# A change to a kernel

A Trainium2 kernel in raw Bass. Each change is traced through the code before it is run; then its result is given, and at the end why.

## The inputs

From the reference program:

~~~python
kernel_name = 'mk_xattn_seq_d4_seqx_r4_3291c4'
~~~

The reference program's inputs, by name, type and shape:

~~~text
x: float32 [16, 128, 256]
ctx_768: float32 [16, 128, 192]
mask_BxS2_if1: int32 [16, 128]
L0_xattn_ln1_g: float32 [256]
L0_xattn_ln1_b: float32 [256]
L0_xattn_a1_Wq: float32 [256, 1024]
L0_xattn_a1_Wk: float32 [256, 1024]
L0_xattn_a1_Wv: float32 [256, 1024]
L0_xattn_a1_Wo: float32 [1024, 256]
L0_xattn_a1_bo: float32 [256]
L0_xattn_ln2_g: float32 [256]
L0_xattn_ln2_b: float32 [256]
L0_xattn_a2_Wq: float32 [256, 1024]
L0_xattn_a2_Wk: float32 [192, 1024]
L0_xattn_a2_Wv: float32 [192, 1024]
L0_xattn_a2_Wo: float32 [1024, 256]
L0_xattn_a2_bo: float32 [256]
L0_xattn_ln3_g: float32 [256]
L0_xattn_ln3_b: float32 [256]
L0_xattn_ff_Wp: float32 [256, 2048]
L0_xattn_ff_bp: float32 [2048]
L0_xattn_ff_Wo: float32 [1024, 256]
L0_xattn_ff_bo: float32 [256]
L1_xattn_Wq: float32 [256, 2048]
L1_xattn_Wk: float32 [192, 2048]
L1_xattn_Wv: float32 [192, 2048]
L1_xattn_Wo: float32 [2048, 256]
L1_xattn_gamma: float32 [256]
L1_xattn_beta: float32 [256]
L2_xattn_Wq: float32 [256, 1024]
L2_xattn_Wk: float32 [192, 1024]
L2_xattn_Wv: float32 [192, 1024]
L2_xattn_Wo: float32 [1024, 256]
L2_xattn_bo: float32 [256]
L2_xattn_gamma: float32 [256]
L2_xattn_beta: float32 [256]
L3_xattn_Wq1: float32 [256, 1024]
L3_xattn_Wk1: float32 [256, 1024]
L3_xattn_Wv1: float32 [256, 1024]
L3_xattn_Wo1: float32 [1024, 256]
L3_xattn_bo1: float32 [256]
L3_xattn_Wq2: float32 [256, 1024]
L3_xattn_Wk2: float32 [192, 1024]
L3_xattn_Wv2: float32 [192, 1024]
L3_xattn_Wo2: float32 [1024, 256]
L3_xattn_bo2: float32 [256]
L3_xattn_Wp: float32 [256, 2048]
L3_xattn_bp: float32 [2048]
L3_xattn_W2: float32 [1024, 256]
L3_xattn_b2: float32 [256]
L3_xattn_g1: float32 [256]
L3_xattn_be1: float32 [256]
L3_xattn_g2: float32 [256]
L3_xattn_be2: float32 [256]
L3_xattn_g3: float32 [256]
L3_xattn_be3: float32 [256]
~~~

## The kernel

This version passes the check below. Parts that the changes do not touch are left out, as marked.

~~~python
from contextlib import ExitStack
import concourse.bass as bass
from concourse import mybir
ALU = mybir.AluOpType
ACT = mybir.ActivationFunctionType
F32 = mybir.dt.float32
F32R = mybir.dt.float32r
I32 = mybir.dt.int32
AX_X = mybir.AxisListType.X
P = 128
B = 16
D = 256
DC = 192
DB = DC - P
INNER = 1024
HD = 64
# ... lines 17 to 19 left out
D1 = 256
GROUPS = B // 2
GT = 2 * P
EPS = 1e-5
MAGIC = float(0x5F3759DF)
NEG = -1e30
CH = 1024
SELF, CROSS, FF, L1 = "self", "cross", "ff", "l1"
KIND = [SELF, CROSS, FF, L1, CROSS, SELF, CROSS, FF]
LAST = len(KIND) - 1
L1PH = KIND.index(L1)
# ... lines 31 to 44 left out
BIASES = ["L0_xattn_a1_bo", "L0_xattn_a2_bo", "L0_xattn_ff_bo", None, "L2_xattn_bo",
          "L3_xattn_bo1", "L3_xattn_bo2", "L3_xattn_b2"]
HIDDEN_BIAS = {2: "L0_xattn_ff_bp", 7: "L3_xattn_bp"}
Q_SCALE = [HD ** -0.5, HD ** -0.5, None, None, 1.0, HD ** -0.5, HD ** -0.5, None]
# ... lines 49 to 55 stand in the diff
    return sum(counts[:ph])
def attends(ph):
    return ph <= LAST and KIND[ph] in (SELF, CROSS)
LOOP = 2
def later(ph, g, left, n):
    return (ph, g + n) if left >= n else (ph + 1, n - left - 1)
def projected(ph, g, left):
    after = later(ph, g, left, 1)
    return after if attends(ph) and attends(after[0]) else None
def prepared(ph, g, left):
# ... lines 66 to 82 stand in the diff
    G_BASE.append(_n + opening_uses(_p))
    _n = G_BASE[-1] + (GROUPS - 2) * body_uses(_p, LOOP) + body_uses(_p, 1) + body_uses(_p, 0)
G_BASE.append(_n)
assert all(n % 2 == 0 for n in G_BASE)
# ... lines 87 to 90 left out
def halves_before(ph, g):
    if isinstance(g, int):
        return uses_before(ph, g) // 2
    return G_BASE[ph] // 2 + g * (body_uses(ph, LOOP) // 2)
def halves_behind(ph, g):
    return G_BASE[ph + 1] // 2 if isinstance(g, int) and g == GROUPS - 1 else halves_before(ph, g + 1)
def quads_before(ph, g):
    return GROUPS * before(QUADS, ph) + g * QUADS[ph]
# ... lines 99 to 104 left out
def build(nc, t, out):
    with ExitStack() as ctx:
        def sb(name, shape, dt=F32):
            return ctx.enter_context(nc.sbuf_tensor(name, shape, dt))
        def sem(name):
            return ctx.enter_context(nc.semaphore(name))
        X = sb("X", [P, B, D])
        XB = sb("XB", [P, 2, D])
        WAh, WAl = sb("WAh", [P, 6 * CH], F32R), sb("WAl", [P, 6 * CH], F32R)
        WBh, WBl = sb("WBh", [P, 2 * CH], F32R), sb("WBl", [P, 2 * CH], F32R)
        raw = sb("raw", [P, 8 * CH])
        big = sb("big", [P, 8 * CH])
        Oh, Ol = sb("Oh", [P, 2 * CH], F32R), sb("Ol", [P, 2 * CH], F32R)
        hTh, hTl = sb("hTh", [P, 2, GT], F32R), sb("hTl", [P, 2, GT], F32R)
# ... lines 119 to 125 left out
        bo_rows = sb("bo_rows", [P, 9, D])
        norm_cols = sb("norm_cols", [P, len(NORMS), 2, 2])
        hid_cols = sb("hid_cols", [P, 2, 16])
        negmax = sb("negmax", [P, 4, 4])
        esum = sb("esum", [P, 4, 4])
# ... lines 131 to 152 stand in the diff
        raw_o1 = big[:, 4 * CH:8 * CH].rearrange("p (c n) -> p c n", c=16)
        NA = 12 * P
        psS = [ctx.enter_context(nc.psum_tensor(f"psS{i}", [P, 512], F32)) for i in range(3)]
        psT = ctx.enter_context(nc.psum_tensor("psT", [P, 512], F32))
        psO = [ctx.enter_context(nc.psum_tensor(f"psO{i}", [P, 512], F32)) for i in range(2)]
        psG = [ctx.enter_context(nc.psum_tensor(f"psG{i}", [P, 512], F32)) for i in range(2)]
# ... lines 159 to 164 left out
        mask_loaded = sem("mask_loaded")
        stored = sem("stored")
        ident_ready = sem("ident_ready")
        k_zeroed = sem("k_zeroed")
        wa_rounded, wa_split = sem("wa_rounded"), sem("wa_split")
        wb_rounded, wb_split = sem("wb_rounded"), sem("wb_split")
        g_full = sem("g_full")
        g_drained = [sem("g_drained0"), sem("g_drained1")]
        ln_step = sem("ln_step")
        z_ready = sem("z_ready")
        x_turned = sem("x_turned")
        c_turned = sem("c_turned")
        cu_copied = sem("cu_copied")
# ... lines 178 to 184 stand in the diff
        p_ready = sem("p_ready")
        t_full = sem("t_full")
        pt_ready = sem("pt_ready")
        pv_done = sem("pv_done")
        o_rounded, o_drained = sem("o_rounded"), sem("o_drained")
# ... lines 190 to 193 left out
        gh_done, gl_done = sem("gh_done"), sem("gl_done")
        post_step = sem("post_step")
        post_done = sem("post_done")
        pre_turned, pre_q, pre_k = sem("pre_turned"), sem("pre_q"), sem("pre_k")
# ... lines 198 to 204 stand in the diff
                yield raw[:, 0:4 * CH].rearrange("p (c n) -> p c n", c=2), w[0].rearrange("(c p) n -> p c n", p=P)
                yield raw[:, 6 * CH:8 * CH].rearrange("p (c n) -> p c n", c=8), w[1].rearrange("(c p) n -> p c n", p=P)
                return
            if KIND[ph] == L1:
# ... lines 209 to 237 left out
        def product_parts(W, n):
            h, e = n % H1, n % 2
            ps = psG[n % 2]
            if n < H1:
                to = W[:, 0:2 * NA].rearrange("p (c n) -> p c n", c=2)
                of = ps[:, 0:2 * DC].rearrange("p (c n) -> p c n", c=2)
                return [(to[:, :, h * P:(h + 1) * P], of[:, :, 0:P]),
                        (to[:, :, CH + h * DB:CH + (h + 1) * DB], of[:, :, P:DC])]
            rows, at = slice(e * DB, (e + 1) * DB), 2 * NA + H1 * D + (h // 2) * D
# ... lines 247 to 256 left out
        @block.sync
        def _(sp):
            def load_weights(ph):
                for to, src in rows_of(ph):
# ... lines 261 to 284 stand in the diff
                        sp.wait_ge(g_drained[k], halves_behind(ph, g))
                    sp.dma_start(out[bass.ds(2 * g, 2), :, :].rearrange("b p n -> p b n"),
                                 X[:, bass.ds(2 * g, 2), :]).then_inc(stored, 16)
            xs = t["x"].rearrange("b p n -> p b n")
            sp.dma_start(X[:, 0:2, :], xs[:, 0:2, :]).then_inc(x_loaded, 16)
            load_weights(0)
            sp.dma_start(X[:, 2:B, :], xs[:, 2:B, :]).then_inc(x_rest_loaded, 16)
            for ph in range(len(KIND)):
                if ph < LAST and ph + 1 != L1PH + 1:
                    if KIND[ph] != L1:
                        sp.wait_ge(wa_split, wa_due(ph, A_CHUNKS[ph]))
                        sp.wait_ge(wb_split, wb_due(ph, B_CHUNKS[ph]))
                    load_weights(ph + 1)
                if ph + 1 == L1PH:
                    sp.wait_ge(g_full, uses_before(ph, 0))
                    sp.dma_start(raw_v1[:, 0, :], t["L1_xattn_Wv"][0:P, :]).then_inc(big_loaded, 16)
                    sp.dma_start(raw_v1[0:DB, 1, :], t["L1_xattn_Wv"][P:DC, :]).then_inc(big_loaded, 16)
                    sp.dma_start(raw_o1, t["L1_xattn_Wo"].rearrange("(c p) n -> p c n", p=P)).then_inc(big_loaded, 16)
                if attends(ph) and ph and not attends(ph - 1):
                    load_context(ph, 1)
                if ph == L1PH:
                    load_context(ph, 0)
# ... lines 307 to 313 stand in the diff
        def _(pool):
            pool.memset(ident[:, :], 0.0).then_inc(ident_ready, 1)
            pool.wait_ge(ident_ready, 1)
            pool.affine_select(out=ident[:, :], in_=ident[:, :], compare_op=ALU.not_equal, fill=1.0, base=0,
                               pattern=[[-1, P]], channel_multiplier=1).then_inc(ident_ready, 1)
            def low_part(ph, c):
                pool.wait_ge(wa_rounded, wa_due(ph, c + 1))
                to, off = (WAh, WAl) if stacked(ph, c) else (WAl, WAh)
                pool.tensor_tensor(to[:, chunk(c)], raw[:, chunk(c)], off[:, chunk(c)].bitcast(F32),
                                   ALU.subtract).then_inc(wa_split, 1)
            def normalise(ph, g, i):
                qb = quads_before(ph, g)
                pool.wait_ge(rsum_ready, qb + i + 1)
# ... lines 327 to 359 left out
        def _(act):
# ... lines 361 to 369 left out
            def turn_x(ph, g, first):
                use, parity = first
                for b in range(2):
                    ps = psG[(parity + b) % 2]
                    act.wait_ge(g_full, use + b + 1)
                    if KIND[ph] == L1:
                        act.activation(hTh[:, :, b * P:(b + 1) * P], ps[:, 0:GT].rearrange("p (c n) -> p c n", c=2),
                                       ACT.Copy).then_inc(x_turned, 1)
                        continue
                    for c in range(2):
                        ins = act.activation(hTh[:, c, b * P:(b + 1) * P], ps[:, c * P:(c + 1) * P], ACT.Identity,
                                             scale=norm_cols[:, ph, 0, c:c + 1], bias=norm_cols[:, ph, 1, c:c + 1])
                    ins.then_inc(x_turned, 1)
            def turn_c(ph, first):
                use, parity = first
                for b in range(2):
                    ps = psG[(parity + b) % 2]
                    act.wait_ge(g_full, use + b + 1)
                    if KIND[ph] == L1:
                        act.activation(cA[:, b * P:(b + 1) * P], ps[:, 0:P], ACT.Copy).then_inc(c_turned, 1)
                    else:
                        act.activation(cTh[:, :, b * P:(b + 1) * P], ps[:, 0:GT].rearrange("p (c n) -> p c n", c=2),
                                       ACT.Copy).then_inc(c_turned, 1)
            def exps(ph, g, i, scores):
                qb = quads_before(ph, g)
                act.wait_ge(max_ready, qb + i + 1)
                for h in range(4):
                    ins = act.activation(Pr[:, i % 4, h * P:(h + 1) * P], scores[:, h * P:(h + 1) * P], ACT.Exp,
                                         bias=negmax[:, i % 4, h:h + 1], accum_out=esum[:, i % 4, h:h + 1])
                ins.then_inc(exp_done, 1)
# ... lines 400 to 462 left out
            def mlp(ph, g, left):
                nxt, ub = prepared(ph, g, left), uses_before(ph, g)
# ... lines 465 to 471 left out
                def round_hidden(m):
                    act.wait_ge(hidden_done, gh_due(ph, g, m + 1))
                    act.activation(Oh[:, m * GT:(m + 1) * GT], Uf[:, m % 4, :], ACT.Copy).then_inc(gh_done, 1)
# ... lines 475 to 477 left out
                    round_hidden(m - 1)
                round_hidden(7)
                if nxt:
# ... lines 481 to 511 stand in the diff
                for to, of in product_parts(WAh, n):
                    ins = act.activation(to, of, ACT.Copy)
                ins.then_inc(pre_hi, 1)
            bodies = {SELF: attention, CROSS: attention, FF: mlp, L1: reassociated}
# ... lines 516 to 521 left out
            for ph in range(len(KIND)):
                if KIND[ph] == L1:
                    act.wait_ge(g_full, G_BASE[ph] - opening_uses(ph))
                    for n in range(2 * H1):
                        h, s = n % H1, n % 2
                        if n < H1:
                            act.wait_ge(pre_turned, n + 1)
                            if n >= 2:
                                act.wait_ge(pre_full, n - 1)
                            act.activation(Pr[:, 2 * s, :], psS[s][:, :], ACT.Copy).then_inc(pre_q, 1)
# ... lines 532 to 539 stand in the diff
                        if ph > 0:
                            act.wait_ge(g_full, G_BASE[ph] - opening_uses(ph))
                    act.activation(WBh[:, chunk(c)], raw[:, chunk(6 + c)], ACT.Copy).then_inc(wb_rounded, 1)
                if attends(ph) and opening_uses(ph):
                    prep = PREP_USES[KIND[ph]]
# ... lines 545 to 550 left out
        def _(dve):
            def moments_part(step, done, st, m, y, a, c, e, n):
                if n == 0:
                    dve.wait_ge(step, done)
# ... lines 555 to 571 left out
                else:
                    k, at = divmod(n - 5, 3)
# ... lines 574 to 580 left out
            NORM_PARTS = 16
            def norm_part(ph, g, n):
                done = LN_STEPS * norms_before(ph, g)
                if KIND[ph] == L1:
                    if n == 0:
                        for b in range(2):
                            dve.tensor_copy(Z[:, b:b + 1, :], X[:, bass.ds(2 * g + b, 1), :]).then_inc(z_ready, 1)
                elif n == 0:
                    for b in range(2):
                        dve.bn_stats(stats[:, b, :], X[:, bass.ds(2 * g + b, 1), :].rearrange("p b n -> p (b n)")).then_inc(ln_step, 1)
                elif n < NORM_PARTS - 1:
                    moments_part(ln_step, done + 2, stats, means[:, :], rstd, sa, sc, ve[:, :], n - 1)
                else:
                    dve.wait_ge(ln_step, done + LN_STEPS)
                    for b in range(2):
                        dve.tensor_scalar(Z[:, b:b + 1, :], X[:, bass.ds(2 * g + b, 1), :], means[:, b:b + 1], rstd[:, 3, b:b + 1],
                                          ALU.subtract, ALU.mult).then_inc(z_ready, 1)
            def normalise_tokens(ph, g):
                for n in range(NORM_PARTS):
                    norm_part(ph, g, n)
            def turn_x(ph, g, first):
                use, parity = first
                r, done = 2 * (GROUPS * ph + g), 4 * norms_before(ph, g)
                for b in range(2):
                    k = (parity + b) % 2
                    ps, cols = psG[k], slice(b * P, (b + 1) * P)
# ... lines 607 to 615 left out
                    dve.wait_ge(turn_step, done + 2 * b + 2)
                    dve.tensor_tensor(hTl[:, :, cols], hTf[:, :, cols], hTh[:, :, cols].bitcast(F32),
                                      ALU.subtract).then_inc(g_drained[k], 1)
            def turn_c(ph, g, first):
                use, parity = first
                n = 2 * context_preps_before(ph, g)
                for b in range(2):
                    k = (parity + b) % 2
                    ps, cols = psG[k], slice(b * P, (b + 1) * P)
                    dve.wait_ge(g_full, use + b + 1)
                    dve.wait_ge(c_turned, n + b + 1)
                    if KIND[ph] == L1:
                        dve.tensor_copy(cB[0:DB, b, 0, :], ps[0:DB, P:2 * P])
                        dve.tensor_copy(cB[DB:P, b, 1, :], ps[DB:P, P:2 * P]).then_inc(g_drained[k], 1)
                    else:
# ... lines 631 to 636 stand in the diff
            def score_maxima(ph, g, i):
                dve.wait_ge(s_full, quads_before(ph, g) + i + 1)
                maxima(ph, g, i, psS[i % 3][:, :].rearrange("p (h n) -> p h n", h=4))
            def reciprocals(ph, g, i):
                dve.wait_ge(exp_done, quads_before(ph, g) + i + 1)
                dve.reciprocal(rsum[:, i % 4, :], esum[:, i % 4, :]).then_inc(rsum_ready, 1)
            def drain_turned(ph, g, i):
                dve.wait_ge(t_full, quads_before(ph, g) + i + 1)
                dve.tensor_copy(PT[:, i % 2, :], psT[:, :]).then_inc(pt_ready, 1)
            def low_o(ph, g, o):
                dve.wait_ge(o_rounded, o_before(ph, g) + o + 1)
                dve.tensor_tensor(o_parts(Ol, o), psO[o % 2][:, :].rearrange("p (b n) -> p b n", b=2),
                                  o_parts(Oh, o).bitcast(F32), ALU.subtract).then_inc(o_drained, 1)
            def residual(ph, g, b, use, k, banks=psG):
                dve.wait_ge(g_full, use + 1)
# ... lines 652 to 659 left out
            def drain_k(u, use):
                dve.wait_ge(g_full, use + 1)
                for e in range(2):
                    rows = slice(e * HD, (e + 1) * HD)
# ... lines 664 to 675 left out
            def attention(ph, g, left):
                ub, proj, nxt = uses_before(ph, g), projected(ph, g, left), prepared(ph, g, left)
# ... lines 678 to 699 left out
                if proj:
                    drain_v(proj[0], 1, ub + 10)
# ... lines 702 to 707 left out
            def mlp(ph, g, left):
                nxt, ub = prepared(ph, g, left), uses_before(ph, g)
                bias = hid_cols[:, list(HIDDEN_BIAS).index(ph), :]
                own_writes(ph, g)
                for m in range(8):
                    dve.wait_ge(gelu_done, gh_due(ph, g, m + 1))
                    if m >= 4:
                        dve.wait_ge(gl_done, gh_due(ph, g, m - 3))
# ... lines 716 to 793 stand in the diff
                    ins = dve.tensor_tensor(to, of, hi.bitcast(F32), ALU.subtract)
                ins.then_inc(pre_lo, 1)
            def low_chunk(ph, c):
                dve.wait_ge(wa_rounded, wa_due(ph, c + 1))
                to, off = (WAh, WAl) if stacked(ph, c) else (WAl, WAh)
                dve.tensor_tensor(to[:, chunk(c)], raw[:, chunk(c)], off[:, chunk(c)].bitcast(F32),
                                  ALU.subtract).then_inc(wa_split, 1)
            bodies = {SELF: attention, CROSS: attention, FF: mlp, L1: reassociated}
            def zero_k():
# ... lines 803 to 808 stand in the diff
                low_chunk(0, c)
                if c == 1:
                    turn_x(0, 0, (0, 0))
            dve.wait_ge(x_rest_loaded, 16)
            for ph in range(len(KIND)):
                if KIND[ph] == L1:
                    own_writes_before_l1 = G_BASE[ph] - opening_uses(ph)
                    for k in (0, 1):
                        dve.wait_ge(g_drained[k], own_writes_before_l1 // 2)
                    normalise_tokens(ph, 0)
                    for n in range(2 * H1):
# ... lines 820 to 823 left out
                        dve.tensor_copy(Pr[:, 2 * s + 1, 0:2 * DC], psO[s][:, 0:2 * DC]).then_inc(pre_k, 1)
                        if n >= 1:
                            low_product(n - 1)
# ... lines 827 to 834 stand in the diff
                    zero_k()
                if attends(ph) and opening_uses(ph):
                    prep = PREP_USES[KIND[ph]]
                    if ph:
                        dve.wait_ge(post_done, B)
                    project(ph, G_BASE[ph] - prep - 12)
                    normalise_tokens(ph, 1)
# ... lines 842 to 846 left out
        def _(pe):
            def three(ps, lh, ll, rh, rl, start, stop):
                pe.matmul(ps, lh, rh, start=start, stop=False)
                pe.matmul(ps, lh, rl, start=False, stop=False)
                return pe.matmul(ps, ll, rh, start=False, stop=stop)
            def bank_free(ph, g, k):
                pe.wait_ge(g_drained[k % 2], halves_before(ph, g) + k // 2)
            def turn_x(ph, g, first, free):
                r = 2 * (GROUPS * ph + g)
                for b in range(2):
                    k = first + b
                    free(k)
                    pe.wait_ge(z_ready, r + b + 1)
                    for c in range(2):
                        ins = pe.transpose(psG[k % 2][:, c * P:(c + 1) * P], Z[:, b, c * P:(c + 1) * P], ident[:, :])
                    ins.then_inc(g_full, 1)
            def turn_c(ph, g, first, free):
                pe.wait_ge(context_loaded, 32 * (context_preps_before(ph, g) + 1))
                for b in range(2):
                    k = first + b
                    free(k)
                    for c in range(2):
                        ins = pe.transpose(psG[k % 2][:, c * P:(c + 1) * P], cRaw[:, b, c * P:(c + 1) * P], ident[:, :])
                    ins.then_inc(g_full, 1)
            def turn_probabilities(ph, g, i):
                qb = quads_before(ph, g)
# ... lines 873 to 912 left out
                def free(k):
                    bank_free(ph, g, k)
                def scores(i):
                    b, j = i % 2, i // 2
                    if i >= 3:
                        pe.wait_ge(exp_done, qb + i - 2)
                    for p in range(2):
                        f = 2 * j + p
                        ins = pe.matmul(psS[i % 3][:, p * GT:(p + 1) * GT], Q[:, f, b * P:(b + 1) * P],
                                        K[:, f, b, :, :].rearrange("p e n -> p (e n)"), start=True, stop=True)
                    ins.then_inc(s_full, 1)
                def weigh(i):
                    b, j = i % 2, i // 2
                    pe.wait_ge(pt_ready, qb + i + 1)
                    if b == 0 and j >= 2:
                        pe.wait_ge(o_drained, ob + j - 1)
                    for h in range(4):
                        e, at = h % 2, b * GT + (h // 2) * P
                        ins = pe.matmul(psO[j % 2][e * HD:(e + 1) * HD, at:at + P],
                                        V[:, b, (4 * j + h) * HD:(4 * j + h + 1) * HD], PT[:, i % 2, h * P:(h + 1) * P],
                                        start=True, stop=True)
                    ins.then_inc(pv_done, 1)
                def merge(b, k):
                    free(k)
                    pe.wait_ge(wb_split, wb_due(ph, B_CHUNKS[ph]))
                    pe.wait_ge(o_drained, ob + 4)
                    for f in range(PAIRS):
                        o = slice(b * CH + f * P, b * CH + (f + 1) * P)
                        w = slice(f * D, (f + 1) * D)
                        ins = three(psG[k % 2][:, 0:D], Oh[:, o], Ol[:, o], WBh[:, w], WBl[:, w], f == 0, f == PAIRS - 1)
                    ins.then_inc(g_full, 1)
# ... lines 944 to 970 left out
            def mlp(ph, g, left):
                nxt, hb = prepared(ph, g, left), halves_before(ph, g)
                def free(k):
                    bank_free(ph, g, k)
                pe.wait_ge(g_drained[1], hb)
                pe.wait_ge(wa_split, wa_due(ph, 4))
                for m in range(8):
                    if m >= 4:
                        pe.wait_ge(hidden_done, gh_due(ph, g, m - 3))
                    for part in range(2):
                        for c in range(2):
                            at = (2 * c + part) * CH + m * P
# ... lines 983 to 988 left out
                for b in range(2):
                    pe.wait_ge(g_drained[b], hb)
                    for m in range(8):
                        if b == 0:
                            pe.wait_ge(gl_done, gh_due(ph, g, m + 1))
                        o, w = slice(m * GT + b * P, m * GT + (b + 1) * P), slice(m * D, (m + 1) * D)
                        ins = three(psO[b][:, 0:D], Oh[:, o], Ol[:, o], WBh[:, w], WBl[:, w], m == 0, m == 7)
                    ins.then_inc(g_full, 1)
# ... lines 997 to 1013 stand in the diff
                                            start=False, stop=True, skip_group_check=True)
                    ins.then_inc(s_full, 1)
# ... lines 1016 to 1022 stand in the diff
                    for e in range(2):
# ... lines 1024 to 1065 stand in the diff
                    if 2 <= n < H1:
                        pe.wait_ge(pre_q, n - 1)
                    if n >= 2:
                        pe.wait_ge(pre_k, n - 1)
                    if n == H1:
                        pe.wait_ge(big_loaded, 48)
                    for d in range(2):
                        at = h * D1 + d * P
# ... lines 1074 to 1101 left out
                pe.wait_ge(raw_loaded, raw_due(L1PH))
# ... lines 1103 to 1110 left out
            for ph in range(len(KIND)):
                if KIND[ph] == L1:
                    first = (G_BASE[ph] - opening_uses(ph)) // 2
                    for k in (0, 1):
                        pe.wait_ge(g_drained[k], first)
# ... lines 1116 to 1124 stand in the diff
                    first = (G_BASE[ph] - PREP_USES[KIND[ph]] - 12) // 2
                    def free(k):
                        pe.wait_ge(g_drained[k % 2], first + k // 2)
                    free(1)
# ... lines 1129 to 1136 left out
def kernel(**inputs):
# ... lines 1138 to 1146 left out
    rows = BIASES[:L1PH] + ["L1_xattn_gamma"] + BIASES[L1PH + 1:] + ["L1_xattn_beta"]
# ... lines 1148 to 1157 left out
~~~

## The check

Each version is built for the chip and then run in the instruction-level simulator with its race detector on. The run must end, and the outputs must be finite and agree with the reference within bounds. A version can fail by a data race, a semaphore race, a deadlock, NaN or inf, wrong values, a read of memory that it has not written, or a refusal by the build. The simulator fills memory that was never written with NaN and refuses most reads of bytes that still belong to an earlier tile.

## Change 1, to the kernel above

~~~diff
--- before.py
+++ after.py
@@ -49,7 +49,7 @@
 V_SCALE = [1.0, 1.0, None, None, HD ** -0.5, 1.0, 1.0, None]
 QUADS = [{SELF: 8, CROSS: 8, FF: 0, L1: 4}[k] for k in KIND]
 O_USES = [{SELF: 4, CROSS: 4, FF: 0, L1: 4}[k] for k in KIND]
-PREP_USES = {SELF: 2, CROSS: 4, FF: 2, L1: 4}
+PREP_USES = {SELF: 2, CROSS: 4, FF: 2, L1: 2}
 A_CHUNKS = [{SELF: 6, CROSS: 6, FF: 4, L1: 0}[k] for k in KIND]
 B_CHUNKS = [{SELF: 2, CROSS: 2, FF: 2, L1: 0}[k] for k in KIND]
 def before(counts, ph):
@@ -66,17 +66,26 @@
     if attends(ph):
         after = later(ph, g, left, 2)
         return after if attends(after[0]) or left == 1 else None
+    if KIND[ph] == L1:
+        return (ph, g + 2) if left >= 2 else None
     after = later(ph, g, left, 1)
     return None if after[0] in (L1PH, LAST + 1) and left == 0 else after
 def prep_uses(group):
     return PREP_USES[KIND[group[0]]] if group else 0
+def l1_order(left):
+    if left == 0:
+        return ["M0", "M1"]
+    order = ["T0", "T1", "T2", "M0", "T3", "C0", "C1", "M1", "T4", "T5"]
+    return order + ["X0", "X1"] if left >= 2 else order
 def body_uses(ph, left):
-    main = {SELF: 2, CROSS: 2, FF: 2, L1: 8}[KIND[ph]]
+    if KIND[ph] == L1:
+        return len(l1_order(left))
+    main = 2
     return main + 12 * bool(projected(ph, 0, left)) + prep_uses(prepared(ph, 0, left))
 def opening_uses(ph):
     if attends(ph) and not (ph and attends(ph - 1)):
         return 12 + PREP_USES[KIND[ph]] + (PREP_USES[KIND[ph]] if ph == 0 else 0)
-    return PREP_USES[L1] if KIND[ph] == L1 else 0
+    return 12 if KIND[ph] == L1 else 0
 G_BASE = []
 _n = 0
 for _p in range(LAST + 1):
@@ -131,22 +140,23 @@
         rsum = sb("rsum", [P, 4, 4])
         stats, means, ve = sb("stats", [P, 2, 6]), sb("means", [P, 2]), sb("ve", [P, 2])
         sa, sc, rstd = sb("sa", [P, 3, 2]), sb("sc", [P, 2, 2]), sb("rstd", [P, 4, 2])
-        pstats, pmeans, pve = sb("pstats", [P, 1, 6]), sb("pmeans", [P, 1]), sb("pve", [P, 1])
-        psa, psc, prstd = sb("psa", [P, 3, 1]), sb("psc", [P, 2, 1]), sb("prstd", [P, 4, 1])
+        pstats, pmeans, pve = sb("pstats", [P, 2, 6]), sb("pmeans", [P, 2]), sb("pve", [P, 2])
+        psa, psc, prstd = sb("psa", [P, 3, 2]), sb("psc", [P, 2, 2]), sb("prstd", [P, 4, 2])
         Q = big[:, 0:2 * CH].rearrange("p (f n) -> p f n", f=PAIRS)
         K = big[:, 2 * CH:6 * CH].rearrange("p (f b e n) -> p f b e n", f=PAIRS, b=2, e=2)
         V = big[:, 6 * CH:8 * CH].rearrange("p (b n) -> p b n", b=2)
         GE, Uf = Pr[:, :, 0:GT], Pr[:, :, GT:2 * GT]
         TT = big[:, 0:12 * GT].rearrange("p (m n) -> p m n", m=12)
-        Sm = big[:, 12 * GT:16 * GT].rearrange("p (s h n) -> p s h n", s=2, h=4)
-        cA = big[:, 16 * GT:17 * GT]
-        cB = big[:, 17 * GT:19 * GT].rearrange("p (b e n) -> p b e n", b=2, e=2)
-        cU = big[:, 19 * GT:21 * GT].rearrange("p (b n) -> p b n", b=2)
-        maskb = big[:, 21 * GT:22 * GT].rearrange("p (b n) -> p b n", b=2)
-        maski = big[:, 22 * GT:23 * GT].bitcast(I32)
-        R1 = big[:, 23 * GT:24 * GT]
-        R2 = big[:, 24 * GT:25 * GT]
-        R3 = big[:, 25 * GT:26 * GT]
+        cA = big[:, 12 * GT:13 * GT]
+        cB = big[:, 13 * GT:15 * GT].rearrange("p (b e n) -> p b e n", b=2, e=2)
+        cU = big[:, 15 * GT:17 * GT].rearrange("p (b n) -> p b n", b=2)
+        R1 = big[:, 17 * GT:19 * GT].rearrange("p (b n) -> p b n", b=2)
+        R2 = big[:, 19 * GT:21 * GT].rearrange("p (b n) -> p b n", b=2)
+        R3 = big[:, 21 * GT:23 * GT].rearrange("p (b n) -> p b n", b=2)
+        mask_row = big[0:1, 24 * GT:24 * GT + B * P].bitcast(I32)
+        mask_added = WBh[0:1, 12 * P:12 * P + GT]
+        ones_row = sb("ones_row", [1, P], F32R)
+        U_hi, U_lo = (Oh, WBh), (Ol, WBl)
         raw_q1 = raw[:, 0:4 * CH].rearrange("p (c n) -> p c n", c=2)
         raw_k1 = raw[:, 4 * CH:8 * CH].rearrange("p (c n) -> p c n", c=2)
         raw_v1 = big[:, 0:4 * CH].rearrange("p (c n) -> p c n", c=2)
@@ -178,7 +188,7 @@
         turn_step = sem("turn_step")
         s_full = sem("s_full")
         max_ready = sem("max_ready")
-        mask_added = sem("mask_added")
+        ones_ready = sem("ones_ready")
         mask_ready = sem("mask_ready")
         exp_done = sem("exp_done")
         rsum_ready = sem("rsum_ready")
@@ -198,7 +208,7 @@
         pre_full, pre_hi, pre_lo = sem("pre_full"), sem("pre_hi"), sem("pre_lo")
         MOMENT_STEPS = 9 + 9
         LN_STEPS = 2 + MOMENT_STEPS
-        POST_STEPS = 1 + MOMENT_STEPS + 2
+        POST_STEPS = 2 + MOMENT_STEPS + 4
         def rows_of(ph):
             w = [t[n] for n in WEIGHTS[ph]]
             if KIND[ph] == FF:
@@ -261,24 +271,20 @@
                     sp.dma_start(to, src).then_inc(raw_loaded, 16)
             def load_context(ph, g):
                 n = context_preps_before(ph, g)
+                src = t["ctx_768"][bass.ds(2 * g, 2), :, :].rearrange("b p n -> p b n")
                 if ph > 1 or not isinstance(g, int) or g > 0:
                     sp.wait_ge(c_turned, 2 * n)
                 if ph == L1PH and not (isinstance(g, int) and g == 0):
                     sp.wait_ge(cu_copied, g)
                 if ph == L1PH + 1 and isinstance(g, int) and g == 0:
                     sp.wait_ge(cu_copied, GROUPS)
-                src = t["ctx_768"][bass.ds(2 * g, 2), :, :].rearrange("b p n -> p b n")
                 sp.dma_start(cRaw[:, :, 0:DC], src).then_inc(context_loaded, 16)
                 sp.dma_start(cRaw[:, :, DC:2 * P], src[:, :, P:DC]).then_inc(context_loaded, 16)
-            def load_mask(g):
-                rows = t["mask_BxS2_if1"][bass.ds(2 * g, 2), :].rearrange("b n -> (b n)")
-                sp.dma_start(maski, rows.partition_broadcast(P)).then_inc(mask_loaded, 16)
             def body(ph, g, left):
+                nxt = prepared(ph, g, left)
                 if KIND[ph] == L1 and left:
-                    sp.wait_ge(mask_ready, g + 1)
-                    load_mask(g + 1)
-                nxt = prepared(ph, g, left)
-                if nxt and KIND[nxt[0]] in (CROSS, L1):
+                    load_context(ph, g + 1)
+                elif nxt and KIND[nxt[0]] == CROSS:
                     load_context(*nxt)
                 if ph == LAST:
                     for k in (0, 1):
@@ -307,7 +313,7 @@
                     sp.wait_ge(pre_turned, H1)
                     load_weights(ph + 1)
                     sp.wait_ge(pre_full, 2 * H1)
-                    load_mask(0)
+                    sp.dma_start(mask_row, t["mask_BxS2_if1"].rearrange("b n -> (b n)").unsqueeze(0)).then_inc(mask_loaded, 16)
                 groups(sp, body, ph)
             sp.wait_ge(stored, 16 * GROUPS)
         @block.gpsimd
@@ -481,31 +487,41 @@
                     turn_x(*nxt, (ub, 0))
             def reassociated(ph, g, left):
                 nxt, ub, qb = prepared(ph, g, left), uses_before(ph, g), quads_before(ph, g)
+                at = l1_order(left).index
                 def round_u(i):
                     act.wait_ge(pv_done, qb + i + 1)
-                    if i == 2:
-                        act.wait_ge(g_full, ub + 7)
-                    j = i % 2
-                    act.activation(Oh[:, j * 512:(j + 1) * 512], psO[0][:, :], ACT.Copy)
-                    act.activation(Oh[:, CH + j * GT:CH + (j + 1) * GT], psO[1][:, 0:GT], ACT.Copy).then_inc(o_rounded, 1)
-                for u in (1, 3, 5):
-                    act.wait_ge(g_full, ub + u + 1)
-                    act.activation(TT[:, 2 * u:2 * u + 2, :], psG[1][:, :].rearrange("p (m n) -> p m n", m=2),
-                                   ACT.Copy, scale=D1 ** -0.5).then_inc(g_drained[1], 1)
-                for i in range(4):
-                    exps(ph, g, i, Sm[:, i % 2, :, :].rearrange("p h n -> p (h n)"))
-                for i in range(3):
-                    round_u(i)
+                    U, j = U_hi[i // 2], i % 2
+                    act.activation(U[:, j * 512:(j + 1) * 512], psO[0][:, :], ACT.Copy)
+                    act.activation(U[:, CH + j * GT:CH + (j + 1) * GT], psO[1][:, 0:GT], ACT.Copy).then_inc(o_rounded, 1)
+                exps(ph, g, 0, psS[0])
+                exps(ph, g, 1, psS[1])
+                exps(ph, g, 2, psS[2])
+                if left:
+                    drain_t(0, ub + at("T0"), 0)
+                exps(ph, g, 3, psS[0])
+                round_u(0)
+                if left:
+                    drain_t(1, ub + at("T1"), 1)
+                    drain_t(2, ub + at("T2"), 0)
+                round_u(1)
+                round_u(2)
+                round_u(3)
+                if left:
+                    drain_t(3, ub + at("T3"), 0)
+                    turn_c(ph, (ub + at("C0"), 1))
+                    drain_t(4, ub + at("T4"), 0)
+                    drain_t(5, ub + at("T5"), 1)
                 if nxt:
-                    turn_x(*nxt, (ub + 7, 1))
-                round_u(3)
-                if nxt:
-                    turn_c(nxt[0], (ub + 9, 1))
+                    turn_x(*nxt, (ub + at("X0"), 0))
                 if left == 0:
                     act.wait_ge(g_full, G_BASE[ph + 1] - opening_uses(ph + 1))
                     act.wait_ge(raw_loaded, raw_due(ph + 1))
                     for c in range(A_CHUNKS[ph + 1]):
                         round_chunk(ph + 1, c)
+            def drain_t(u, use, k):
+                act.wait_ge(g_full, use + 1)
+                act.activation(TT[:, 2 * u:2 * u + 2, :], psG[k][:, :].rearrange("p (m n) -> p m n", m=2),
+                               ACT.Copy, scale=D1 ** -0.5).then_inc(g_drained[k], 1)
             def round_product(n):
                 h, e = n % H1, n % 2
                 act.wait_ge(pre_full, n + 1)
@@ -532,8 +548,11 @@
                         if n >= 1:
                             round_product(n - 1)
                     round_product(2 * H1 - 1)
-                    turn_x(ph, 0, (G_BASE[ph] - 4, 0))
-                    turn_c(ph, (G_BASE[ph] - 2, 0))
+                    turn_x(ph, 0, (G_BASE[ph] - 12, 0))
+                    turn_c(ph, (G_BASE[ph] - 10, 0))
+                    for u in range(6):
+                        drain_t(u, G_BASE[ph] - 8 + u, u % 2)
+                    turn_x(ph, 1, (G_BASE[ph] - 2, 0))
                 for c in range(B_CHUNKS[ph]):
                     if c == 0:
                         act.wait_ge(raw_loaded, raw_due(ph))
@@ -631,6 +650,8 @@
                         dve.tensor_tensor(cTl[:, :, cols], ps[:, 0:GT].rearrange("p (c n) -> p c n", c=2),
                                           cTh[:, :, cols].bitcast(F32), ALU.subtract).then_inc(g_drained[k], 1)
                 if KIND[ph] == L1:
+                    if not (isinstance(g, int) and g == 0):
+                        dve.wait_ge(pv_done, quads_before(ph, g))
                     dve.tensor_copy(cU[:, :, 0:DC], cRaw[:, :, 0:DC]).then_inc(cu_copied, 1)
             def maxima(ph, g, i, scores):
                 dve.reduce_max(negmax[:, i % 4, :], scores, AX_X, negate=True).then_inc(max_ready, 1)
@@ -716,78 +737,82 @@
                     dve.scalar_tensor_tensor(Uf[:, m % 4, :], hidden_ps[m % 4][:, 0:GT], bias[:, m:m + 1], GE[:, m % 4, :],
                                              ALU.add, ALU.mult).then_inc(hidden_done, 1)
                     if nxt:
-                        norm_part(*nxt, 2 * m)
-                        norm_part(*nxt, 2 * m + 1)
+                        for n in range(3 * m, min(3 * m + 3, NORM_PARTS)):
+                            norm_part(*nxt, n)
                 if nxt:
                     turn_x(*nxt, (ub, 0))
                 for b in range(2):
                     residual(ph, g, b, ub + prep_uses(nxt) + b, b, psO)
             def reassociated(ph, g, left):
                 nxt, ub, qb = prepared(ph, g, left), uses_before(ph, g), quads_before(ph, g)
+                at = l1_order(left).index
                 own_writes(ph, g)
-                if nxt:
-                    normalise_tokens(*nxt)
-                dve.wait_ge(mask_loaded, 16 * g + 16)
-                dve.tensor_scalar(maskb.rearrange("p b n -> p (b n)"), maski, 0, NEG, ALU.is_equal,
-                                  ALU.mult).then_inc(mask_ready, 1)
-                for u in (0, 2, 4):
-                    dve.wait_ge(g_full, ub + u + 1)
-                    dve.tensor_scalar(TT[:, 2 * u:2 * u + 2, :], psG[0][:, :].rearrange("p (m n) -> p m n", m=2),
-                                      D1 ** -0.5, None, ALU.mult).then_inc(g_drained[0], 1)
-                dve.wait_ge(mask_ready, g + 1)
-                def masked(i):
-                    dve.wait_ge(s_full, qb + i + 1)
-                    if i >= 2:
-                        dve.wait_ge(exp_done, qb + i - 1)
-                    dve.tensor_tensor(Sm[:, i % 2, :, :], psS[i % 3][:, :].rearrange("p (h n) -> p h n", h=4),
-                                      maskb[:, i // 2:i // 2 + 1, :].to_broadcast([P, 4, P]), ALU.add).then_inc(mask_added, 1)
-                    dve.wait_ge(mask_added, 4 * g + i + 1)
-                    maxima(ph, g, i, Sm[:, i % 2, :, :])
                 def low_u(i):
                     dve.wait_ge(o_rounded, o_before(ph, g) + i + 1)
-                    j = i % 2
+                    j, hi, lo = i % 2, U_hi[i // 2], U_lo[i // 2]
                     for cols, of in ((slice(j * 512, (j + 1) * 512), psO[0][:, :]),
                                      (slice(CH + j * GT, CH + (j + 1) * GT), psO[1][:, 0:GT])):
-                        ins = dve.tensor_tensor(Ol[:, cols], of, Oh[:, cols].bitcast(F32), ALU.subtract)
+                        ins = dve.tensor_tensor(lo[:, cols], of, hi[:, cols].bitcast(F32), ALU.subtract)
                     ins.then_inc(o_drained, 1)
-                def post_norm(b, ub, offset, k):
-                    done = POST_STEPS * (2 * g + b)
-                    dve.wait_ge(g_full, ub + offset + 1)
-                    dve.tensor_tensor(R1.unsqueeze(1), psG[k][:, 0:D].unsqueeze(1), X[:, bass.ds(2 * g + b, 1), :],
+                def add_stream(b):
+                    use = at(f"M{b}")
+                    k = use % 2
+                    dve.wait_ge(g_full, ub + use + 1)
+                    dve.tensor_tensor(R1[:, b:b + 1, :], psG[k][:, 0:D].unsqueeze(1), X[:, bass.ds(2 * g + b, 1), :],
                                       ALU.add).then_inc(g_drained[k], 1)
-                    dve.wait_ge(g_drained[k], halves_before(ph, g) + offset // 2 + 1)
-                    dve.bn_stats(pstats[:, 0, :], R1).then_inc(post_step, 1)
+                    dve.wait_ge(g_drained[k], halves_before(ph, g) + use // 2 + 1)
+                    dve.bn_stats(pstats[:, b, :], R1[:, b, :]).then_inc(post_step, 1)
+                def post_norm():
+                    done = POST_STEPS * g
                     for n in range(14):
-                        moments_part(post_step, done + 1, pstats, pmeans[:, :], prstd, psa, psc, pve[:, :], n)
-                    dve.wait_ge(post_step, done + 1 + MOMENT_STEPS)
-                    dve.tensor_scalar(R2, R1, pmeans[:, :], prstd[:, 3, :], ALU.subtract, ALU.mult).then_inc(post_step, 1)
-                    dve.wait_ge(post_step, done + 2 + MOMENT_STEPS)
-                    dve.tensor_tensor(R3, R2, bo_rows[:, L1PH, :], ALU.mult).then_inc(post_step, 1)
-                    dve.wait_ge(post_step, done + 3 + MOMENT_STEPS)
-                    dve.tensor_tensor(X[:, bass.ds(2 * g + b, 1), :], R3.unsqueeze(1), bo_rows[:, 8:9, :],
-                                      ALU.add).then_inc(post_done, 1)
-                masked(0)
-                masked(1)
+                        moments_part(post_step, done + 2, pstats, pmeans[:, :], prstd, psa, psc, pve[:, :], n)
+                    done = done + 2 + MOMENT_STEPS
+                    dve.wait_ge(post_step, done)
+                    for b in range(2):
+                        dve.tensor_scalar(R2[:, b, :], R1[:, b, :], pmeans[:, b:b + 1], prstd[:, 3, b:b + 1],
+                                          ALU.subtract, ALU.mult).then_inc(post_step, 1)
+                    for b in range(2):
+                        dve.wait_ge(post_step, done + 1 + b)
+                        dve.tensor_tensor(R3[:, b, :], R2[:, b, :], bo_rows[:, L1PH, :], ALU.mult).then_inc(post_step, 1)
+                    for b in range(2):
+                        dve.wait_ge(post_step, done + 3 + b)
+                        dve.tensor_tensor(X[:, bass.ds(2 * g + b, 1), :], R3[:, b:b + 1, :], bo_rows[:, 8:9, :],
+                                          ALU.add).then_inc(post_done, 1)
+                def norms(first, last):
+                    if nxt:
+                        for n in range(first, last):
+                            norm_part(*nxt, n)
+                score_maxima(ph, g, 0)
+                score_maxima(ph, g, 1)
                 reciprocals(ph, g, 0)
-                masked(2)
+                score_maxima(ph, g, 2)
                 reciprocals(ph, g, 1)
                 drain_turned(ph, g, 0)
-                masked(3)
                 reciprocals(ph, g, 2)
+                score_maxima(ph, g, 3)
                 drain_turned(ph, g, 1)
                 low_u(0)
+                norms(0, 1)
                 reciprocals(ph, g, 3)
+                if left:
+                    write_mask(g + 1)
                 drain_turned(ph, g, 2)
                 low_u(1)
+                norms(1, 6)
                 drain_turned(ph, g, 3)
                 low_u(2)
-                post_norm(0, ub, 6, 0)
+                norms(6, 16)
+                add_stream(0)
+                low_u(3)
+                if left:
+                    turn_c(ph, g + 1, (ub + at("C0"), 1))
+                add_stream(1)
                 if nxt:
-                    turn_x(*nxt, (ub + 7, 1))
-                low_u(3)
-                if nxt:
-                    turn_c(*nxt, (ub + 9, 1))
-                post_norm(1, ub, 7 + prep_uses(nxt), 1)
+                    turn_x(*nxt, (ub + at("X0"), 0))
+                post_norm()
+            def write_mask(g):
+                dve.tensor_scalar(mask_added, mask_row[:, bass.ds(g * GT, GT)], 0, NEG, ALU.is_equal,
+                                  ALU.mult).then_inc(mask_ready, 1)
             def low_product(n):
                 dve.wait_ge(pre_hi, n + 1)
                 for (to, of), (hi, _) in zip(product_parts(WAl, n), product_parts(WAh, n)):
@@ -803,6 +828,7 @@
                 dve.memset(K[0:HD, :, :, 1, :], 0.0).then_inc(k_zeroed, 1)
                 dve.memset(K[HD:P, :, :, 0, :], 0.0).then_inc(k_zeroed, 1)
             zero_k()
+            dve.tensor_scalar(ones_row[:, :], K[0:1, 0, 0, 1, :], 0.0, 1.0, ALU.mult, ALU.add).then_inc(ones_ready, 1)
             dve.wait_ge(x_loaded, 16)
             normalise_tokens(0, 0)
             for c in range(A_CHUNKS[0]):
@@ -827,8 +853,12 @@
                     low_product(2 * H1 - 1)
                     dve.memset(cB[0:DB, :, 1, :], 0.0).then_inc(k_zeroed, 1)
                     dve.memset(cB[DB:P, :, 0, :], 0.0).then_inc(k_zeroed, 1)
-                    turn_x(ph, 0, (G_BASE[ph] - 4, 0))
-                    turn_c(ph, 0, (G_BASE[ph] - 2, 0))
+                    turn_x(ph, 0, (G_BASE[ph] - 12, 0))
+                    turn_c(ph, 0, (G_BASE[ph] - 10, 0))
+                    dve.wait_ge(mask_loaded, 16)
+                    write_mask(0)
+                    normalise_tokens(ph, 1)
+                    turn_x(ph, 1, (G_BASE[ph] - 2, 0))
                 if ph == L1PH + 1:
                     for c in range(A_CHUNKS[ph]):
                         low_chunk(ph, c)
@@ -997,17 +1027,23 @@
             def reassociated(ph, g, left):
                 nxt, hb = prepared(ph, g, left), halves_before(ph, g)
                 qb, ob = quads_before(ph, g), o_before(ph, g)
+                at = l1_order(left).index
                 def free(k):
                     bank_free(ph, g, k)
                 def scores(i):
                     b, j = i // 2, i % 2
                     tok = slice(b * P, (b + 1) * P)
+                    ps = psS[i % 3]
+                    if i == 0:
+                        pe.wait_ge(mask_ready, g + 1)
                     if i == 3:
-                        pe.wait_ge(mask_added, 4 * g + 1)
+                        pe.wait_ge(exp_done, qb + 1)
+                    pe.matmul(ps[:, :].rearrange("p (h n) -> p h n", h=4), ones_row[:, :],
+                              mask_added[:, tok].unsqueeze(1).to_broadcast([1, 4, P]),
+                              start=True, stop=False, skip_group_check=True)
                     for p in range(2):
-                        ps = psS[i % 3]
                         pe.matmul(ps[:, p * GT:(p + 1) * GT], TT[:, H1 + 2 * j + p, tok],
-                                  cB[:, b, :, :].rearrange("p e n -> p (e n)"), start=True, stop=False, skip_group_check=True)
+                                  cB[:, b, :, :].rearrange("p e n -> p (e n)"), start=False, stop=False, skip_group_check=True)
                         for e in range(2):
                             h = 2 * p + e
                             ins = pe.matmul(ps[:, h * P:(h + 1) * P], TT[:, 4 * j + h, tok], cA[:, tok],
@@ -1016,7 +1052,9 @@
                 def weigh(i):
                     b = i // 2
                     pe.wait_ge(pt_ready, qb + i + 1)
-                    if i >= 1:
+                    if i == 0:
+                        pe.wait_ge(cu_copied, g + 1)
+                    else:
                         pe.wait_ge(o_drained, ob + i)
                     pe.matmul(psO[0][:, :], cU[:, b, 0:P], PT[:, i % 2, :], start=True, stop=True)
                     pairs = PT[:, i % 2, :].rearrange("p (f e n) -> p f e n", f=2, e=2)
@@ -1024,42 +1062,49 @@
                         ins = pe.matmul(psO[1][e * DB:(e + 1) * DB, 0:GT], cU[:, b, P:DC], pairs[:, :, e, :],
                                         start=True, stop=True)
                     ins.then_inc(pv_done, 1)
-                def merge(b, k):
+                def merge(b):
+                    k = at(f"M{b}")
                     free(k)
                     pe.wait_ge(o_drained, ob + 2 * b + 2)
                     for n in range(H1 + H1 // 2):
                         o, w = slice(n * P, (n + 1) * P), slice(2 * NA + n * D, 2 * NA + (n + 1) * D)
-                        ins = three(psG[k % 2][:, 0:D], Oh[:, o], Ol[:, o], WAh[:, w], WAl[:, w], n == 0, n == 11)
+                        ins = three(psG[k % 2][:, 0:D], U_hi[b][:, o], U_lo[b][:, o], WAh[:, w], WAl[:, w], n == 0, n == 11)
                     ins.then_inc(g_full, 1)
-                pe.wait_ge(g_drained[1], hb - 1)
-                for u in range(6):
-                    free(u)
-                    for m in (2 * u, 2 * u + 1):
-                        for c in range(2):
-                            at = c * NA + m * P
-                            ins = three(psG[u % 2][:, (m % 2) * GT:(m % 2 + 1) * GT], WAh[:, at:at + P], WAl[:, at:at + P],
-                                        hTh[:, c, :], hTl[:, c, :], c == 0, c == 1)
-                    ins.then_inc(g_full, 1)
+                def next_tiles(u):
+                    if left:
+                        stream_by_a(u, at(f"T{u}"), free)
                 for k in (0, 1):
-                    pe.wait_ge(g_drained[k], hb + 3)
-                scores(0)
-                scores(1)
-                scores(2)
+                    pe.wait_ge(g_drained[k], hb)
+                for i in range(4):
+                    scores(i)
                 turn_probabilities(ph, g, 0)
-                scores(3)
+                next_tiles(0)
+                weigh(0)
                 turn_probabilities(ph, g, 1)
-                weigh(0)
+                next_tiles(1)
+                weigh(1)
                 turn_probabilities(ph, g, 2)
-                weigh(1)
+                next_tiles(2)
+                weigh(2)
                 turn_probabilities(ph, g, 3)
-                merge(0, 6)
-                weigh(2)
+                merge(0)
+                weigh(3)
+                next_tiles(3)
+                if left:
+                    turn_c(ph, g + 1, at("C0"), free)
+                merge(1)
+                next_tiles(4)
+                next_tiles(5)
                 if nxt:
-                    turn_x(*nxt, 7, free)
-                weigh(3)
-                if nxt:
-                    turn_c(*nxt, 9, free)
-                merge(1, 7 + prep_uses(nxt))
+                    turn_x(*nxt, at("X0"), free)
+            def stream_by_a(u, k, free):
+                free(k)
+                for m in (2 * u, 2 * u + 1):
+                    for c in range(2):
+                        at = c * NA + m * P
+                        ins = three(psG[k % 2][:, (m % 2) * GT:(m % 2 + 1) * GT], WAh[:, at:at + P], WAl[:, at:at + P],
+                                    hTh[:, c, :], hTl[:, c, :], c == 0, c == 1)
+                ins.then_inc(g_full, 1)
             def products_of_weights():
                 def turn(n):
                     h, s = n % H1, n % 2
@@ -1116,9 +1161,15 @@
                     products_of_weights()
                     pe.wait_ge(pre_lo, 2 * H1)
                     turn_x(ph, 0, 0, lambda k: None)
-                    turn_c(ph, 0, 2, lambda k: pe.wait_ge(g_drained[k % 2], first + 1))
-                    pe.wait_ge(g_drained[1], first + 2)
+                    def free(k):
+                        pe.wait_ge(g_drained[k % 2], first + k // 2)
+                    turn_c(ph, 0, 2, free)
+                    free(3)
+                    for u in range(6):
+                        stream_by_a(u, 4 + u, free)
+                    turn_x(ph, 1, 10, free)
                     pe.wait_ge(k_zeroed, 4)
+                    pe.wait_ge(ones_ready, 1)
                 if ph in (0, L1PH + 1):
                     pe.wait_ge(k_zeroed, 2 if ph == 0 else 6)
                 if attends(ph) and opening_uses(ph):
~~~

### Trace

1. Hunks in order.
- `PREP_USES[L1]` goes from 4 to 2.
- `prepared` gains an L1 branch. `l1_order` is new, and `body_uses` and `opening_uses` change for L1.
- Buffers: `pstats` to `prstd` widen to two columns. `Sm`, `maskb` and `maski` go. `mask_row` (big), `mask_added` (WBh), `ones_row` and `U_hi`/`U_lo` arrive, and R1 to R3 widen.
- Semaphores: `ones_ready` replaces the semaphore `mask_added`, and `POST_STEPS` changes.
- SP: the per-group mask load becomes one row load, and the L1 body loads context g+1.
- ACT: `reassociated` is reordered, `drain_t` is new, and the opening is longer.
- DVE: `turn_c` waits on `pv_done`, `mlp` takes its norm parts in threes, `reassociated` and `post_norm` are rewritten, `write_mask` and the `ones_row` write are added, and the opening is longer.
- PE: the mask comes from a matmul, tiles of group g+1 are interleaved, and the opening is longer.

2. Address check. `mask_row` covers columns 6144 to 8192 of `big`, which has 8192. `mask_added` covers 1536 to 1792 of WBh, and the U halves use 0 to 1536. R3 ends at 23*256 = 5888. Nothing overlaps. The row DMA waits for `pre_full` 2*H1, when `raw_o1` has been read.

3. Bank order for left=2: T0 0, T1 1, T2 0, M0 (index 3) 1, T3 0, C0 1, C1 0, M1 (index 7) 1, T4 0, T5 1, X0 0, X1 1. ACT's literal banks 0,1,0,0,0,1 for T0 to T5 agree, as does parity 1 for C0. M1 is the fourth drain of bank 1, after T1, M0 and C0, and `use // 2 + 1` gives 4. For left=0, M0 and M1 take banks 0 and 1. Counts per body are 12, 10 and 2, all even.

4. Can `drain_t(0, ...)` overwrite TT while `scores(3)` reads it? T0 is issued on PE after all four scores, and the Trainium skill's TensorE page says matmuls complete in program order. The wait on T0's `g_full` therefore covers those reads. hTh is rewritten only after X0, which follows T5 on PE.

5. Mask reuse: `write_mask(g + 1)` follows `reciprocals(ph, g, 3)`, which waits for `exp_done` qb+4. `scores(3)` has finished with the old mask by then. PE waits `mask_ready` g+2 before the next group. `scores(3)` reuses psS[0] after `exp_done` qb+1. The mask matmul opens the whole bank with start=True, and the later matmuls accumulate over written columns.

6. cU: `dve.wait_ge(pv_done, quads_before(ph, g))` for g+1 means that all four `weigh` calls of g are done. `weigh(0)` waits `cu_copied` g+1. PT is safe: `drain_turned(2)` comes after `low_u(0)`, hence after `weigh(0)`. WBh half: `round_u(2)` of g+1 waits for a `weigh(2)` that PE issues after the previous `merge(1)`.

7. DVE `post_norm`: there are 2 `bn_stats` increments, then 18 moment steps, then 4, so 24 = `POST_STEPS`. The waits done+1+b and done+3+b each cover the producer. Even with another instruction between the write of R2[0] and its read, this code waits. In `mlp`, parts in threes cover 0 to 15 over m=0..5.

8. Who writes the source of `ones_row`? `zero_k()` issues `dve.memset(K[0:HD, :, :, 1, :], 0.0).then_inc(k_zeroed, 1)`, then the memset of the other half. The next line is `dve.tensor_scalar(ones_row[:, :], K[0:1, 0, 0, 1, :], 0.0, 1.0, ALU.mult, ALU.add)`. Partition 0, f=0, b=0, e=1 lies inside the first memset. Does anything wait on `k_zeroed` on DVE between them? The hunk prints the call and the new line adjacent, and neither carries a wait. The only printed waits on `k_zeroed` are on PE, much later.

9. Does queue order close it? The skill's VectorE page says that the drain between VectorE instructions does not make a same-engine read-after-write safe, and that a semaphore is the ordering. It also says one intervening VectorE instruction removed the staleness in its measurement, and here the second memset intervenes. That is a timing effect, with no completion wait behind it. By semaphores, the write of K by the first memset and the read by `tensor_scalar` are unordered. This is a read-after-write race in the first VectorE instructions of the program, met on every schedule. Passing code of the same form, `pool.memset(ident...)` followed by `pool.wait_ge(ident_ready, 1)`, does wait.

10. Leaving L1: who prepares group (4, 0)? Before, `prepared(3, 7, 0)` fell through to `later`, which gives (4, 0), and L1's last body normalised and turned it. Now the branch returns None for left 1 and 0, and `l1_order(0)` is only M0, M1. `opening_uses(4)` is still 12+4: the projection plus the preparation of group 1. The printed DVE opening runs `project(...)` and then `normalise_tokens(ph, 1)`, with nothing for group 0.

11. `z_ready` stands at 64 after L1, and (4, 1) could raise it at most to 66. `turn_x(4, 1)` on PE waits for r+b+1 with r = 2*(32+1) = 66, so 67, which never comes. SP's `load_context(4, 1)` waits for `c_turned` at 2n, and n appears to include the missing (4, 0); the body of `context_preps_before` is left out. The run would hang at the opening of phase 4, long after the start.

12. Operands: `ones_row` and `mask_added` are F32R written by DVE, and PE reads one partition of each. K of 1 is a legal contraction. PE waits for `ones_ready` before the first use.

13. Two faults stand. The unordered K read sits right after the first memsets, ahead of everything else, and the missing preparation of (4, 0) hangs much later. With the race detector on, the earlier one should be reported first. The remaining doubt is whether the detector counts same-engine VectorE order; if it does, the hang is what remains. The forecast is a data race.

Verdict before the run: it fails with a data race (chance of passing: 3 in 100).

### Result

The version failed with a data race.

~~~text
RaceCondition: Single-core race (core 0)
READ(big) without proper synchronization with prior op WRITE(big) which is DVE instruction #1, but this READ is only synchronized with DVE instructions through #0.
Prior Instruction I-3100 : DVE Memset out=[dt.float32@big_set+2176:[[8192, 64], [256, 16], [1, 128]]] mode=Const constant=0  update:S[k_zeroed]++1
Current Instruction I-3102 : DVE TensorScalarPtr out=[dt.float32r@ones_row_set:[[128, 1], [1, 128]]] in=[dt.float32@big_set+2176:[[8192, 1], [1, 128]], 0, 1] op0=AluOpType.mult reverse0=False op1=AluOpType.add reverse1=False apply_transpose=False is_tensor_scalar_addr=False is_scalar_tensor_tensor=False is_tensor_tensor_scan=False negate_second_output=False  update:S[ones_ready]++1
~~~

## Trying a fix

Step 8 found it: I-3100 is the first memset in `zero_k()`, I-3102 the `ones_row` write, reading `big` with DVE known only through #0, not #1. A wait on `k_zeroed` must separate them. Steps 10 and 11's missing (4, 0) preparation is mended too, with four uses.

~~~diff
--- before.py
+++ after.py
@@ -68,4 +68,6 @@
         return after if attends(after[0]) or left == 1 else None
     if KIND[ph] == L1:
+        if left == 0:
+            return later(ph, g, left, 1)
         return (ph, g + 2) if left >= 2 else None
     after = later(ph, g, left, 1)
@@ -75,5 +77,5 @@
 def l1_order(left):
     if left == 0:
-        return ["M0", "M1"]
+        return ["M0", "M1", "X0", "X1", "C0", "C1"]
     order = ["T0", "T1", "T2", "M0", "T3", "C0", "C1", "M1", "T4", "T5"]
     return order + ["X0", "X1"] if left >= 2 else order
@@ -515,4 +517,5 @@
                     turn_x(*nxt, (ub + at("X0"), 0))
                 if left == 0:
+                    turn_c(nxt[0], (ub + at("C0"), 0))
                     act.wait_ge(g_full, G_BASE[ph + 1] - opening_uses(ph + 1))
                     act.wait_ge(raw_loaded, raw_due(ph + 1))
@@ -810,4 +813,6 @@
                 if nxt:
                     turn_x(*nxt, (ub + at("X0"), 0))
+                if left == 0:
+                    turn_c(*nxt, (ub + at("C0"), 0))
                 post_norm()
             def write_mask(g):
@@ -829,4 +834,5 @@
                 dve.memset(K[HD:P, :, :, 0, :], 0.0).then_inc(k_zeroed, 1)
             zero_k()
+            dve.wait_ge(k_zeroed, 2)
             dve.tensor_scalar(ones_row[:, :], K[0:1, 0, 0, 1, :], 0.0, 1.0, ALU.mult, ALU.add).then_inc(ones_ready, 1)
             dve.wait_ge(x_loaded, 16)
@@ -1098,4 +1104,6 @@
                 if nxt:
                     turn_x(*nxt, at("X0"), free)
+                if left == 0:
+                    turn_c(*nxt, at("C0"), free)
             def stream_by_a(u, k, free):
                 free(k)
~~~

The count of 2 on `k_zeroed` covers both memsets before the read. The last L1 body now loads, normalises and turns (4, 0) in six uses, an even count; X0 and C0 both fall on bank 0, as the literals say. `z_ready` then reaches 66 before (4, 1). The risk lies in left-out helpers such as `own_writes` and in ordering that the first race hid, so a pass is likelier than not. Chance of passing: 71 in 100.

The patched version failed with a data race.

~~~text
RaceCondition: Single-core race (core 0)
WRITE(big) without proper synchronization with prior op READ(big) which is DVE instruction #1897, but this WRITE is only synchronized with DVE instructions through #1895.
Prior Instruction I-5137 : DVE TensorTensor wait:S[post_step]>=192 out=[dt.float32@X_set+3840:[[4096, 128], [1, 256]]] in=[dt.float32@big_set+5632:[[8192, 128], [1, 256]], dt.float32@bo_rows_set+2048:[[2304, 128], [1, 256]]] op=AluOpType.add  update:S[post_done]++1
Current Instruction I-5150 : DVE Memset out=[dt.float32@big_set+2176:[[8192, 64], [256, 16], [1, 128]]] mode=Const constant=0  update:S[k_zeroed]++1
~~~

### A second try, on top of the first

The first fault is gone: both memsets at the start are now ordered before `ones_row`, and the run reached the end of L1, where a race shows that the first one hid. I-5137 waits for `post_step` 192, which is 24 * 8, so it is the last body's write of X from `R3[:, 1, :]`, at column 5632. I-5150 is the first memset in the second `zero_k()`; `K` spans columns 2048 to 6144. The change moved R3 from column 6400, past `K`, to 5376 to 5888, inside it. Nothing on DVE awaits the two last reads, #1896 and #1897, whose increments go to `post_done`; the printed wait for `post_done` B stands behind `zero_k()`. The repair must place that wait ahead of it: 2 * 8 increments make B, so both reads are covered.

~~~diff
--- before.py
+++ after.py
@@ -869,4 +869,5 @@
                     for c in range(A_CHUNKS[ph]):
                         low_chunk(ph, c)
+                    dve.wait_ge(post_done, B)
                     zero_k()
                 if attends(ph) and opening_uses(ph):
~~~

Eight L1 bodies raise `post_done` by 2 each, so 16 is reached by DVE instructions already issued and the new wait cannot deadlock. It orders every read of R3 before both memsets; R1 and R2 were already covered through `post_step`. Another overlap in `big`, or an error in phase 4's opening after the added preparation, could still be hidden, since the run had not got that far. Chance of passing: 78 in 100.

The patched version passed the check.

The run confirms both waits and the added preparation together; the preparation's hunks were never tested alone, nor was the patched version run on a chip. The patch cures the faults. Of the six uses of the last L1 body, `M0` and `M1` are the merges, so the preparation of (4, 0) takes four. That preparation is put back, where the change had dropped it, and the rest of the change stays. The new waits hold the `ones_row` write until both first memsets end, and the second `zero_k()` until the last `post_norm` ends. The later `dve.wait_ge(post_done, B)` in phase 4's opening is now redundant.

## Why change 1 failed

The deciding rule: a DVE read must be ordered after the DVE write by a wait or an explicit drain, and queue order does not count. Before the change no printed DVE instruction read the columns that the first memsets had just zeroed, and the first printed PE uses of `K` wait for `k_zeroed`.

The second run gives the same rule for a write over bytes that an earlier DVE instruction read: a wait or an explicit drain must order it after that read. Before the change R3 lay outside `K`. Of the three buffers only R1 reached into it, at columns 5888 to 6144, and the later `post_step` waits covered its reads.

On a chip the first pair is probably safe. The page's held rule, which it calls a model, holds an instruction whose output starts in another quadrant than the last one. The second memset starts at partition 64 and `ones_row` at 0, so each would be held until earlier DVE work finishes. The page also measured that one intervening DVE instruction removes the staleness. This pair was not run on a chip.

The trace in hindsight. Steps 8 and 9 decided it, with the right pair and reason.

Step 9 is false in "with no completion wait behind it": by the page's held model both the second memset (start partition 64 after 0) and the `tensor_scalar` (0 after 64) wait for all earlier DVE instructions. Other numbers recount correctly, 6144 to 8192, 24, 66 and 67 included.

The result settles step 13's doubt: the checker does not count DVE queue order. The hang of steps 10 and 11 was not run, since the first try already added the preparation of (4, 0) to the last L1 body. Step 11's `c_turned` part rested on a left-out body.

The trace passed over the second `zero_k()`. Step 2 compared the buffers of L1 with one another, but not R1 to R3 with the `K` that phase 4 zeroes. All three now lie inside `K`, and the unordered reads of R3 were the race of the second run. So step 2's "Nothing overlaps" does not hold against `K`, and step 13's "Two faults stand" is one short.

To carry over. When a change makes a Vector instruction read what an earlier Vector instruction wrote, or moves a buffer that an earlier Vector instruction uses under a later Vector write, look for an explicit drain between them or a semaphore wait that orders them: on the earlier instruction or on a Vector compute instruction issued after it, directly or through another engine. An intervening instruction or queue order alone does not satisfy this checker.
